# A change to a kernel

A Trainium2 kernel in raw Bass. Each change is traced through the code before it is run; then its result is given, and at the end why.

## The inputs

From the reference program:

~~~python
kernel_name = 'mk_gnn_resnorm_d2_gnn_r64_b9f274'
~~~

The reference program's inputs, by name, type and shape:

~~~text
x: float32 [100000, 128]
src: int32 [25000]
dst: int32 [25000]
edge_attr_3: float32 [25000, 3]
L0_gnn_W1: float32 [128, 131]
L0_gnn_b1: float32 [128]
L0_gnn_W2: float32 [128, 256]
L1_gnn_Wq: float32 [3, 128, 128]
L1_gnn_bq: float32 [3, 128]
L1_gnn_Wk: float32 [3, 128, 128]
L1_gnn_bk: float32 [3, 128]
L1_gnn_Wv: float32 [3, 128, 128]
L1_gnn_bv: float32 [3, 128]
L1_gnn_Ws: float32 [3, 128, 128]
L1_gnn_bs: float32 [3, 128]
~~~

## The kernel

This version passes the check below. Parts that the changes do not touch are left out, as marked.

~~~python
import numpy as np
import concourse.bass as bass
from concourse import mybir
from concourse.alu_op_type import AluOpType as ALU
from contextlib import ExitStack
FP32 = mybir.dt.float32
BF16 = mybir.dt.bfloat16
I32 = mybir.dt.int32
U8 = mybir.dt.uint8
ACT = mybir.ActivationFunctionType
N_NODES, N_EDGES, D = 100000, 25000, 128
P = 128
J = 4
T = P * J
NT = -(-N_EDGES // T)
NC = NT * J
NS = NC * P
HC = NC // 2
LAYERS = 3
DENSE_TILES = -(-N_NODES // T)
UNROLL = 4
FIRST = -UNROLL
SPLIT = 96
SKIP_AT = LAYERS * (D + 1)
LAST_AT = SKIP_AT + LAYERS * D
NBIAS = LAST_AT + D
ATTRS = 4
TERMS = 9 * ATTRS
ROWS = 96
BIG = 1.0e30
EPS = 1e-5
SKIP = 1.0e6
def iterations_end(last):
    return UNROLL * -(-(NT + last + 1) // UNROLL)
SRC_LAST, DST_LAST, A_LAST, B_LAST = 7, 7, 4, 7
SRC_NODES = FIRST
DST_NODES = SRC_NODES + iterations_end(SRC_LAST) - FIRST
FIX = 3
GROUPS = (8, 8, 8, 8, 8, 5, 4)
NG = len(GROUPS)
GROUP_FIRST = [sum(GROUPS[:g]) for g in range(NG + 1)]
GC = J * max(GROUPS)
MASKS = 7
LAG = max(GROUPS) + 6
LAYER_END = [NT + LAG + 3] * (LAYERS - 1) + [NT + 6]
NODE_EVERY = [4] * (LAYERS - 1) + [1]
def layer_nodes(l):
    return [i for i in range(FIRST, LAYER_END[l]) if i % NODE_EVERY[l] == 0]
LAYER_NODES = [DST_NODES + iterations_end(DST_LAST) - FIRST + sum(len(layer_nodes(k)) for k in range(l)) for l in range(LAYERS)]
def group_of(i, phase):
    g = [g for g in range(NG) if i == GROUP_FIRST[g + 1] - 1 + phase]
    return g[0] if g else None
def gnn_program(nc, x, xsrc_idx, xdst_idx, slot_ids, dst_pad, wT, w1a, w1b, w2a, w2b,
                wqT, wkT, bq, wv, bv, ws, bs, bs_col, which_part, out):
    ctx = ExitStack()
    with ctx:
        def sb(name, shape, dt=FP32):
            return ctx.enter_context(nc.sbuf_tensor(name, shape, dt))
        def pb(name, shape=(P, 512), dt=FP32):
            return ctx.enter_context(nc.psum_tensor(name, list(shape), dt))
        def sem(name):
            return ctx.enter_context(nc.semaphore(name))
        U = [nc.dram_tensor(f"u{l}", (2 * NS, D), FP32).ap() for l in range(LAYERS)]
        msg_d = nc.dram_tensor("msg_d", (NS, D), FP32).ap()
        hs_d = nc.dram_tensor("hs_d", (NS, D), FP32).ap()
        map_d = nc.dram_tensor("map_d", (N_NODES, 1), FP32).ap()
        found_d = nc.dram_tensor("found_d", (NT, P, J), FP32).ap()
        srcslot_d = nc.dram_tensor("srcslot_d", (NT, P, J), I32).ap()
        scat_d = nc.dram_tensor("scat_d", (NT, P, J), I32).ap()
        attr_d = nc.dram_tensor("attr_d", (3 * ATTRS, NS), BF16).ap()
        seg_d = nc.dram_tensor("seg_d", (NC, 2 * P), U8).ap()
        lanes_d = nc.dram_tensor("lanes_d", (NC, MASKS * P), FP32).ap()
        link_d = nc.dram_tensor("link_d", (3, 2 * NC), FP32).ap()
        cross_d = nc.dram_tensor("cross_d", (1, 2 * NC), FP32).ap()
        tail_d = nc.dram_tensor("tail_d", (1, NS), BF16).ap()
        fix_d = [nc.dram_tensor(f"fix_d{l}", (FIX, NC * (D + 1)), BF16).ap() for l in range(LAYERS)]
        ident = sb("ident", [P, P])
        one = sb("one", [1, P])
        which = sb("which", [TERMS, 3])
# ... lines 80 to 125 left out
        def phase(name, shape, dt=FP32):
            return shared.enter_context(nc.sbuf_tensor(name, shape, dt))
# ... lines 128 to 182 left out
        NODE_STEPS, OUT_STEPS = 6, 4
        Z_STEP, Y_STEP, X1_STEP = 1, 2, 5
        block = ctx.enter_context(nc.Block())
        def pipeline(eng, step, last, nodes_from=None, every=1, nodes_until=None, back=10, flat=False):
            end, block = iterations_end(last), UNROLL * every
            def node_at(i):
                if nodes_from is None or i % every or (nodes_until is not None and i >= nodes_until):
                    return None
                return nodes_from + (i - FIRST) // every
            def stages(i):
                edge = [0 <= i - s < NT for s in range(-2, back + 1)]
                n = node_at(i - i % every)
                return edge + [n is not None and 0 <= n - s < DENSE_TILES for s in range(-3, 11)]
            def run(i, known, turn=0):
                n = node_at(known)
                if n is None:
                    node = (0, 0, lambda s: False)
                else:
                    node = (turn * UNROLL + n, n % UNROLL, lambda s: 0 <= n - s < DENSE_TILES)
                step(i, known % UNROLL, lambda s: 0 <= known - s < NT, node)
# ... lines 203 to 207 left out
            while i < end:
                blocks = 0
                while i + block * (blocks + 1) <= end and all(
                        stages(k) == stages(i) for k in range(i + block * blocks, i + block * (blocks + 1))):
                    blocks += 1
# ... lines 213 to 221 left out
        def settle(eng):
            eng.sem_inc(s_passed, 1)
        def after(eng, chain, n):
            if not (isinstance(n, int) and n <= 0):
                eng.wait_ge(chain, n)
        def count(base, t, k=1):
            return t * k + (base + k)
        def slot_count(base, t, u, ring, by=16):
            return (t - u) * (by // ring) + (base + by)
        def node_slots(ring, u):
            return 16 * len(range(u, DENSE_TILES, ring))
        def in_slot(ring, u, phases, by=16):
            return by * phases * len(range(u, NT, ring))
        def bias_rows(at, n, copies):
            return biases[:, at:at + n].unsqueeze(1).broadcast_to([SPLIT, copies, n])
        def node_row(t):
            return t * T if not isinstance(t, int) else min(t * T, N_NODES - T)
        def rows_of(a, r0):
            return a[bass.ds(r0, T), :].rearrange("(p j) f -> p j f", p=P)
        def step_at(i, step):
            return i * NODE_STEPS + (step - NODE_STEPS)
        def node_load(sp, i, u, on):
            if on(-2):
                t, k = i + 2, (u + 2) % 4
                if not isinstance(t, int) or t >= 4:
                    sp.wait_ge(dve_node, step_at(t - 3, Y_STEP))
                sp.dma_start(xr[:, k], rows_of(x, node_row(t))).then_inc(x_in[k], 16)
        def node_store(sp, i, u, on):
            if on(9):
                t, k = i - 9, (u - 9) % 2
                sp.wait_ge(act_out, count(0, t))
                if isinstance(t, int) and t == DENSE_TILES - 1:
                    sp.wait_ge(o_out[1 - k], node_slots(2, 1 - k))
                sp.dma_start(rows_of(out, node_row(t)), ob[:, k]).then_inc(o_out[k], 16)
        def node_pe(pe, i, u, on, y_bank=1):
# ... lines 257 to 266 left out
            def h3():
                if on(6):
                    t, k = i - 6, (u - 6) % 2
                    pe.wait_ge(act_h2T, count(0, t))
                    pe.wait_ge(act_x1T, count(0, min(i - 4, DENSE_TILES - 1) if isinstance(i, int) else i - 4))
                    if on(7) and not on(4):
                        pe.wait_ge(dve_node, step_at(i - 1, Z_STEP if y_bank == 1 else 2))
                    nc.tensor.matmul(bank[2][:, :].rearrange("p (j f) -> p j f", j=J), parts[:, :],
# ... lines 275 to 279 left out
            def y():
                if on(1):
                    t, k = i - 1, (u - 1) % 2
                    pe.wait_ge(act_xT, count(0, t))
                    if on(6) and y_bank == 1:
                        pe.wait_ge(act_h2T, count(0, i - 6))
                    elif on(2):
                        pe.wait_ge(dve_node, step_at(i - 1, Y_STEP))
                    for j in range(J):
                        mm = nc.tensor.matmul(bank[y_bank][:, j * P:(j + 1) * P], xT[:, k, j * P:(j + 1) * P], w2a_s[:, :],
                                              start=True, stop=True)
                    mm.then_inc(pe_y, 1)
            for part in (h3, y) if y_bank == 1 else (y, h3):
                part()
            if on(4):
                t, k = i - 4, u % 2
                pe.wait_ge(act_x1T, count(0, t))
                pe.wait_ge(act_xT, count(0, min(i, DENSE_TILES - 1) if isinstance(i, int) else i))
                if on(5) and not on(0):
                    pe.wait_ge(act_h1T, count(0, t - 1))
                nc.tensor.matmul(bank[0][:, :], ws_s[:, 0, :], x1T[:, k, :], start=True, stop=True).then_inc(pe_h1, 1)
# ... lines 301 to 310 left out
            if on(5):
                t, k = i - 5, (u - 5) % 2
                pe.wait_ge(act_h1T, count(0, t))
                pe.wait_ge(dve_node, step_at(min(i, DENSE_TILES) if isinstance(i, int) else i, Y_STEP))
                if on(6) and (y_bank != 1 or not on(1)):
                    pe.wait_ge(act_h2T, count(0, t - 1))
                nc.tensor.matmul(bank[1][:, :], ws_s[:, 1, :], h1T[:, k, :], start=True, stop=True).then_inc(pe_h2, 1)
        def node_x(act, i, u, on):
            if on(0):
                t, k = i, u % 2
                act.wait_ge(pe_xT, count(0, t))
                if on(2):
                    act.wait_ge(pe_y, count(0, t - 2))
                nc.scalar.activation(xT[:, k, :], bank[0][:, :], ACT.Copy).then_inc(act_xT, 1)
# ... lines 325 to 347 left out
        def node_out(act, i, u, on):
            if on(8):
                t, k = i - 8, u % 2
                act.wait_ge(dve_node, step_at(i - 1, 5))
                if on(10):
                    act.wait_ge(o_out[k], slot_count(0, t - 2, k, 2))
                for j in range(J):
                    op = nc.scalar.activation(ob[:, k, j, :], zb[:, u % 4, j, :], ACT.Identity,
                                              scale=ri[:, u % 4, 0, j:j + 1], bias=fbias[:, u % 4, j:j + 1])
                op.then_inc(act_out, 1)
        def passed(dve, chain, at):
            after(dve, chain, at)
            dve.sem_inc(chain, 1)
        def sums(dve, rows, chain, at):
            after(dve, chain, at)
            for src, st in rows:
                for j in range(J):
                    op = nc.vector.bn_stats(st[:, j, :], src[:, j, :])
            op.then_inc(chain, 1)
        def means(dve, rows, chain, at):
            dve.wait_ge(chain, at)
            settle(dve)
            for st, m in rows:
                for j in range(J):
                    op = nc.vector.bn_aggr(m[:, j, :], st[:, j, :])
            op.then_inc(chain, 1)
        def root(variance, r, done):
            nc.scalar.activation(r, variance, ACT.Sqrt, bias=eps_s[:, 0:1]).then_inc(done, 1)
        def minus_mean(out, m, inv):
            return nc.vector.scalar_tensor_tensor(out, m[:, :, 0], -1.0, inv, ALU.mult, ALU.mult)
        def before(on):
            return slice(0 if on(7) else 1, 2 if on(2) else 1)
        def has_sums(on):
            return on(1) or on(6)
        def had_sums(on):
            return on(2) or on(7)
        def node_zy(dve, i, u, on, y_bank=1):
# ... lines 385 to 388 left out
            def z(n):
                if on(6):
                    dve.wait_ge(pe_z, count(0, i - 6))
                    if on(10):
                        dve.wait_ge(act_out, count(0, i - 10))
                    nc.vector.tensor_tensor(zb[:, (u - 6) % 4], bank[2][:, :].rearrange("p (j f) -> p j f", j=J),
                                            x1[:, (u - 6) % 4], ALU.add).then_inc(dve_node, 1)
                else:
                    passed(dve, dve_node, n)
            def y(n):
                if on(1):
                    dve.wait_ge(pe_y, count(0, i - 1))
                    nc.vector.scalar_tensor_tensor(yb[:, (u - 1) % 2], bank[y_bank][:, :].rearrange("p (j f) -> p j f", j=J), 0.0,
                                                   xr[:, (u - 1) % 4], ALU.max, ALU.add).then_inc(dve_node, 1)
                else:
                    passed(dve, dve_node, n)
            for n, part in enumerate((z, y) if y_bank == 1 else (y, z)):
                part(at + n)
        def node_inv(dve, i, u, on):
            at = step_at(i, 0)
            if had_sums(on):
                dve.wait_ge(act_root, count(0, i - 2))
                nc.vector.reciprocal(ri[:, (u - 7) % 4, before(on)], rs[:, before(on)]).then_inc(dve_node, 1)
            elif has_sums(on):
                passed(dve, dve_node, at + 2)
        def node_sums(dve, i, u, on):
            at = step_at(i, 0)
            if has_sums(on):
                sums(dve, [(zb[:, (u - 6) % 4], stat[:, 0])] * on(6) + [(yb[:, (u - 1) % 2], stat[:, 1])] * on(1), dve_node, at + 2)
            elif had_sums(on):
                passed(dve, dve_node, at + 3)
# ... lines 420 to 432 left out
        def node_means(dve, i, u, on):
            at, r = step_at(i, 0), u % 2
            if has_sums(on):
                means(dve, [(stat[:, 0], mv[:, r, 0])] * on(6) + [(stat[:, 1], mv[:, r, 1])] * on(1), dve_node, at + 4)
            elif had_sums(on):
                passed(dve, dve_node, at + 5)
        def edge_inv(dve, s, k, i, u, on, chain, at, roots):
            if on(s + 1):
                dve.wait_ge(edge_root, count(roots, i - s - 1))
                nc.vector.reciprocal(eri[:, (u - s - 1) % 2], ers[:, :]).then_inc(chain, 1)
            elif on(s):
                passed(dve, chain, at + k)
        def edge_sums(dve, s, k, i, u, on, chain, at, src):
            if on(s):
                sums(dve, [(src, estat)], chain, at + k)
            elif on(s + 1):
                passed(dve, chain, at + k + 1)
        def edge_means(dve, s, k, i, u, on, chain, at):
            if on(s):
                means(dve, [(estat, emv[:, (u - s) % 2])], chain, at + k + 2)
            elif on(s + 1):
                passed(dve, chain, at + k + 3)
        def edge_minus_mean(dve, s, k, i, u, on, chain, at):
            r = (u - s - 1) % 2
            if on(s + 1):
                dve.wait_ge(chain, at + k + 1)
                minus_mean(ebias[:, r], emv[:, r], eri[:, r]).then_inc(chain, 1)
            elif on(s):
                passed(dve, chain, at + k + 2)
        def edge_rows(a, t, base=0):
            return a[bass.ds(t * T + base, T), :].rearrange("(j p) f -> p j f", p=P)
        i_in = [sem(f"i_in{k}") for k in range(4)]
        seg_in = [sem(f"seg_in{k}") for k in range(4)]
        hr_in = [sem(f"hr_in{k}") for k in range(3)]
        fix_in = [sem(f"fix_in{k}") for k in range(2)]
        s_cols, s_fixd, s_fixout, s_fixbias, s_segout = (sem(n) for n in ("s_cols", "s_fixd", "s_fixout", "s_fixbias", "s_segout"))
# ... lines 469 to 498 left out
        def seg_rows(t):
            return seg_d[bass.ds(t * J, J), :].rearrange("c e -> (c e)").unsqueeze(0).broadcast_to([P, J * 2 * P])
        def chunk_rows(v):
            return v.rearrange("p (j f) -> p j f", j=J)
        def wait_all(eng, pairs):
            for s, n in pairs:
                eng.wait_ge(s, n)
        node_end = [(o_out[k], node_slots(2, k)) for k in range(2)]
        prep_end = [(attr_io, 32), (terms_clear, 2), (parts_ready, 2), (s_w, 176), (consts_ready, 2), (s_scout, 16), (s_mapset, 16),
                    (masks_ready, 1)]
        src_end = ([(q[k], in_slot(2, k, 1)) for q in S_out for k in range(2)]
                   + [(m_out[k], in_slot(4, k, 1, 64)) for k in range(4)] + [(s_lanes, 176)])
        dst_end = [(q[k], in_slot(2, k, 1)) for q in (e1_out, f_out) for k in range(2)] + [(act_hT, NT)]
        def layer_end(l):
            done = [(ah_out[k], in_slot(4, k, l + 1)) for k in range(4)] + [(a_v, NT * (l + 1)), (soft_dve, 6 * NG * (l + 1))]
            if l == LAYERS - 1:
                return done + node_end
            return (done + [(e1_out[k], in_slot(2, k, l + 2)) for k in range(2)]
                    + [(b_v[1], 4 * NT * (l + 1)), (relu_ready, NT * (l + 1))])
        def layer_steps(l, step):
            n = LAYER_NODES[l]
            for i in range(FIRST, LAYER_END[l]):
                on = [0 <= i - s < NT for s in range(-8, 80)]
                if i % NODE_EVERY[l]:
                    step(i, lambda s: on[s + 8], (0, 0, lambda s: False))
                else:
                    seen = [0 <= n - s < DENSE_TILES for s in range(-8, 20)]
                    step(i, lambda s: on[s + 8], (n, n % UNROLL, lambda s: seen[s + 8]))
                    n += 1
        def soft_count(l, g, step, steps):
            return (l * NG + g) * steps + step
        def tile_group(t):
            return max(g for g in range(NG) if GROUP_FIRST[g] <= t)
        def chunks_of(g):
            return GROUP_FIRST[g] * J, GROUPS[g] * J
        def select(t, k, segs, done):
            c = ordcol[:, bass.ds(t * J, J)].unsqueeze(2).broadcast_to([P, J, P])
            nc.vector.tensor_tensor(sel[:, k], segs[:, :, 0, :], c, ALU.is_equal).then_inc(done, 1)
        def carry(dve, t, k, segs, j, ps, chain, at, weight=None, linked=None):
            after(dve, chain, at + j)
            before = g1T[:, k, j * P - 1:j * P] if j else g1T[:, 1 - k, T - 1:T]
            if isinstance(t, int) and t == 0 and j == 0:
                before = zcol[:, :]
            if weight is not None:
                nc.vector.tensor_tensor(carry_col[:, :], before, weight, ALU.mult).then_inc(s_vl, 1)
                linked[0] += 1
                dve.wait_ge(s_vl, linked[0])
                before = carry_col[:, :]
            nc.vector.scalar_tensor_tensor(g1T[:, k, j * P:(j + 1) * P], segs[:, j, 1, :],
                                           before, ps[:, j * P:(j + 1) * P], ALU.mult, ALU.add).then_inc(chain, 1)
        def group_weight(t, j):
            return carry_w[:, GROUP_FIRST.index(t):GROUP_FIRST.index(t) + 1] if t and j == 0 and t in GROUP_FIRST else None
        def chunk_major(shift):
            return bass.AP(dst_pad.tensor, shift, [[P, HC], [HC * P, 2], [1, P]])
# ... lines 553 to 561 left out
        def _(sp):
# ... lines 563 to 619 left out
                    t, k = i - 6, u % 2
                    sp.wait_ge(s_a[4], count(0, t))
                    settle(sp)
                    sp.dma_start(edge_rows(U[1], t, NS), r1[:, k]).then_inc(S_out[2][k], 16)
                if on(7):
                    t, k = i - 7, (u - 7) % 2
                    sp.wait_ge(s_a[6], count(0, t))
                    settle(sp)
                    sp.dma_start(edge_rows(U[2], t, NS), r2[:, k]).then_inc(S_out[3][k], 16)
                node_store(sp, *node)
            pipeline(sp, src_step, SRC_LAST, SRC_NODES)
            wait_all(sp, src_end)
            sp.dma_start(cross2_b[:, :, :].rearrange("p c k -> p (c k)"), cross_d.broadcast_to([P, 2 * NC])).then_inc(cross_in, 16)
            def dst_step(i, u, on, node):
                node_load(sp, *node)
                if on(-2):
                    t, k = i + 2, (u + 2) % 4
                    if not isinstance(t, int) or t >= 4:
                        sp.wait_ge(tg_in[k], slot_count(0, t - 4, k, 4, 128))
                        settle(sp)
                    sp.dma_start(gi[:, k, :], xdst_idx[bass.ds(t, 1)].rearrange("o p j -> p (o j)")).then_inc(
                        gi_in[k], 16)
                    sp.dma_start(gm[:, k, :], xsrc_idx[bass.ds(t, 1)].rearrange("o p j -> p (o j)")).then_inc(
                        gi_in[k], 16)
                    if not isinstance(t, int) or t >= 4:
                        sp.wait_ge(t_e[1], count(0, t - 4))
                        settle(sp)
                    sp.dma_start(rr[:, k], edge_rows(msg_d, t)).then_inc(rows_in[k], 16)
                if on(-1):
                    t, k = i + 1, (u + 1) % 4
                    if not isinstance(t, int) or t >= 4:
                        sp.wait_ge(t_v[1], count(0, t - 4, 4))
                        settle(sp)
                    sp.dma_start(seg[:, k], seg_rows(t)).then_inc(seg_in[k], 16)
                if on(2):
                    t, k, k4 = i - 2, u % 2, (u - 2) % 4
                    sp.wait_ge(tg_in[k4], slot_count(0, t, k4, 4, 128))
                    settle(sp)
                    sp.dma_start(found_d[bass.ds(t, 1)].rearrange("o p j -> p (o j)"), found[:, k, :]).then_inc(
                        f_out[k], 16)
                if on(7):
                    t, k = i - 7, (u - 7) % 2
                    sp.wait_ge(edge_ready, count(0, t))
                    settle(sp)
                    sp.dma_start(edge_rows(U[0], t), e1[:, k]).then_inc(e1_out[k], 16)
                if isinstance(i, int) and i == NT + 3:
                    wait_all(sp, [(f_out[k], in_slot(2, k, 1)) for k in range(2)])
                    sp.dma_start(logit_c[:, :].rearrange("p (t j) -> p t j", j=J),
                                 found_d.rearrange("t p j -> p t j")).then_inc(s_fd, 16)
                if isinstance(i, int) and i == NT + 5:
                    sp.wait_ge(s_fc, 3)
                    sp.dma_start(srcslot_d.rearrange("t p j -> p t j"),
                                 idx_all[:, :].rearrange("p (t j) -> p t j", j=J)).then_inc(s_fo, 16)
                node_store(sp, *node)
            pipeline(sp, dst_step, DST_LAST, DST_NODES)
            wait_all(sp, dst_end)
            sp.wait_ge(s_fo, 16)
            def slots_in(t, k):
                sp.dma_start(gi[:, k, :], srcslot_d[bass.ds(t, 1)].rearrange("o p j -> p (o j)")).then_inc(gi_in[k], 16)
            for l in range(LAYERS):
                slots_in(0, 0)
                slots_in(1, 1)
                sp.wait_ge(terms_clear, 4)
                sp.dma_start(fixes[0:FIX].rearrange("p k (j f) -> p (k j) f", j=J),
                             biases[0:SPLIT:32, l * (D + 1):(l + 1) * (D + 1)].unsqueeze(1).broadcast_to([FIX, 2 * J, D + 1])
                             ).then_inc(s_fixbias, 16)
                sp.wait_ge(s_fixd, 2 * (l + 1))
                for n in range(FIX):
                    sp.dma_start(bass.AP(fix_d[l].tensor, n * NC * (D + 1), [[D + 1, HC], [HC * (D + 1), 2], [1, D + 1]]),
                                 fixparts[:, n]).then_inc(s_fixout, 16)
                sp.wait_ge(s_fixout, 16 * FIX * (l + 1))
                def layer_step(i, on, node, l=l):
                    b0, fused = l * NT, l < LAYERS - 1
                    node_load(sp, *node)
                    if on(-2):
                        t, k = i + 2, (i + 2) % 4
                        if t >= 4:
                            sp.wait_ge(ag_in[k], slot_count(in_slot(4, k, l, 64), t - 4, k, 4, 64))
                        if t >= 2:
                            slots_in(t, k)
                    if on(0):
                        t, k = i, i % 2
                        if t >= 2:
                            sp.wait_ge(a_e, count(b0, t - 2))
                        sp.dma_start(ends[FIX:2 * FIX, k, :], tail_d[:, t * T:(t + 1) * T].broadcast_to([FIX, T])).then_inc(
                            fix_in[k], 16)
                        sp.dma_start(fixes[FIX:2 * FIX, k, :], fix_d[l][:, t * J * (D + 1):(t + 1) * J * (D + 1)]).then_inc(
                            fix_in[k], 16)
                    if on(2):
                        t, k = i - 2, (i - 2) % 4
                        sp.wait_ge(ag_in[k], slot_count(in_slot(4, k, l, 64), t, k, 4, 64))
                        sp.dma_start(edge_rows(hs_d, t), er[:, k, :, 0:D]).then_inc(ah_out[k], 16)
                    g = group_of(i, 2)
                    if g is not None:
                        c, n = chunks_of(g)
                        if l or g:
                            sp.wait_ge(soft_dve, soft_count(l, g, 0, 6))
                        sp.dma_start(lanes[0:n].rearrange("c m e -> c (m e)"), lanes_d[c:c + n, :]).then_inc(lanes_in, 16)
                        sp.dma_start(links[:, :, 1:2 * n + 1], link_d[:, 2 * c:2 * (c + n)].unsqueeze(0)).then_inc(lanes_in, 16)
                    if fused and on(LAG - 3):
                        t = i - LAG + 3
                        sp.wait_ge(ah_out[t % 4], slot_count(in_slot(4, t % 4, l), t, t % 4, 4))
                        if t >= 3:
                            sp.wait_ge(b_e[0], count(b0, t - 3))
                        sp.dma_start(hr[:, t % 3], edge_rows(hs_d, t)).then_inc(hr_in[t % 3], 16)
                    if fused and on(LAG - 2):
                        t = i - LAG + 2
                        if t >= 4:
                            sp.wait_ge(b_v[1], count(4 * b0, t - 4, 4))
                        sp.dma_start(bseg[:, t % 4], seg_rows(t)).then_inc(seg_in[t % 4], 16)
                    if fused and on(LAG + 2):
                        t = i - LAG - 2
                        sp.wait_ge(b_rows, count(b0, t))
                        sp.dma_start(edge_rows(U[l + 1], t), e1[:, t % 2]).then_inc(e1_out[t % 2], 16)
                    node_store(sp, *node)
                layer_steps(l, layer_step)
                wait_all(sp, layer_end(l))
            def out_step(i, u, on, node):
                l = LAYERS - 1
                b0 = l * NT
                if on(-1):
                    t, k = i + 1, (i + 1) % 4
                    if t >= 4:
                        sp.wait_ge(b_e[0], count(b0, t - 4))
                    sp.dma_start(er[:, k, :, 0:D], edge_rows(hs_d, t)).then_inc(rows_in[k], 16)
                    if t >= 4:
                        sp.wait_ge(b_v[1], count(4 * b0, t - 4, 4))
                    sp.dma_start(bseg[:, k], seg_rows(t)).then_inc(seg_in[k], 16)
                if on(0):
                    t, k = i, i % 4
                    if t >= 4:
                        sp.wait_ge(b_z, count(0, t - 4))
                    sp.dma_start(skipr[:, k], edge_rows(U[0], t)).then_inc(skip_in[k], 16)
            pipeline(sp, out_step, B_LAST, flat=True)
            wait_all(sp, [(s_fin[k], in_slot(2, k, 1, 64)) for k in range(2)])
        @block.gpsimd
        def _(gp):
            gp.memset(ident[:, :], 0.0).then_inc(s_id, 1)
            gp.wait_ge(s_id, 1)
            gp.affine_select(out=ident[:, :], in_=ident[:, :], compare_op=ALU.not_equal, fill=1.0, base=0,
                             pattern=[[-1, P]], channel_multiplier=1).then_inc(s_id, 1)
            gp.memset(one[:, :], 1.0).then_inc(s_id, 1)
            gp.memset(zcol[:, :], 0.0).then_inc(s_id, 1)
            gp.memset(er[:, :, :, :], 1.0).then_inc(s_id, 1)
            gp.wait_ge(s_id, 5)
            wait_all(gp, prep_end)
            def src_step(i, u, on, node):
                if on(-1):
                    t, k = i + 1, (u + 1) % 4
                    gp.wait_ge(i_in[k], slot_count(0, t, k, 4, 48))
                    if not isinstance(t, int) or t >= 4:
                        gp.wait_ge(s_e[0], count(0, t - 4))
                        gp.wait_ge(s_v[0], (t - 4) * 5 + 1)
                        settle(gp)
                    for j in range(J):
                        gp.indirect_dma_start(er[:, k, j, 0:D], None, x, bass.IndirectOffsetOnAxis(gi[:, k, j:j + 1], 0)
                                              ).then_inc(g_in[k], 16)
                    for j in range(J):
                        gp.indirect_dma_start(map_d, bass.IndirectOffsetOnAxis(gm[:, k, j:j + 1], 0), slotv[:, k, j:j + 1],
                                              None, bounds_check=N_NODES - 1, oob_is_err=False).then_inc(m_out[k], 16)
            pipeline(gp, src_step, SRC_LAST, SRC_NODES)
            wait_all(gp, src_end)
            def dst_step(i, u, on, node):
                if on(1):
                    t, k = i - 1, (u - 1) % 4
                    k2 = (u - 1) % 2
                    gp.wait_ge(gi_in[k], slot_count(0, t, k, 4, 32))
                    if not isinstance(t, int) or t >= 4:
                        gp.wait_ge(t_e[0], count(0, t - 4))
                        gp.wait_ge(t_v[2], (t - 4) * 5 + 1)
                    if not isinstance(t, int) or t >= 2:
                        gp.wait_ge(f_out[k2], slot_count(0, t - 2, k2, 2))
                        settle(gp)
                    for j in range(J):
                        gp.indirect_dma_start(er[:, k, j, 0:D], None, x, bass.IndirectOffsetOnAxis(gi[:, k, j:j + 1], 0)
                                              ).then_inc(tg_in[k], 16)
                        gp.indirect_dma_start(found[:, k2, j:j + 1], None, map_d,
                                              bass.IndirectOffsetOnAxis(gm[:, k, j:j + 1], 0)).then_inc(tg_in[k], 16)
            pipeline(gp, dst_step, DST_LAST, DST_NODES)
            wait_all(gp, dst_end)
            gp.wait_ge(s_fo, 16)
            for l in range(LAYERS):
                def a_step(i, u, on, node, l=l):
                    if on(0):
                        t, k = i, u % 4
                        gp.wait_ge(gi_in[k], slot_count(in_slot(4, k, 1, 32) + in_slot(4, k, l), t, k, 4))
                        if not isinstance(t, int) or t >= 4:
                            gp.wait_ge(a_v, count(l * NT, t - 4))
                            gp.wait_ge(ah_out[k], slot_count(in_slot(4, k, l), t - 4, k, 4))
                            settle(gp)
                        for j in range(J):
                            gp.indirect_dma_start(er[:, k, j, 0:D], None, U[l],
                                                  bass.IndirectOffsetOnAxis(gi[:, k, j:j + 1], 0)).then_inc(ag_in[k], 16)
                pipeline(gp, a_step, A_LAST, back=6)
                wait_all(gp, layer_end(l))
            def out_step(i, u, on, node):
                if on(7):
                    t, k = i - 7, (u - 7) % 4
                    k2 = (u - 7) % 2
                    gp.wait_ge(bi_in[k], slot_count(0, t, k, 4))
                    gp.wait_ge(edge_ready, count(NT, t))
                    settle(gp)
                    for j in range(J):
                        gp.indirect_dma_start(out, bass.IndirectOffsetOnAxis(gi[:, k, j:j + 1], 0), e1[:, k2, j, :],
                                              None, bounds_check=N_NODES - 1, oob_is_err=False).then_inc(s_fin[k2], 16)
            pipeline(gp, out_step, B_LAST)
            wait_all(gp, [(s_fin[k], in_slot(2, k, 1, 64)) for k in range(2)])
        @block.tensor
        def _(pe):
            pe.wait_ge(s_id, 5)
            pe.wait_ge(s_w, 176)
            pe.wait_ge(consts_ready, 2)
# ... lines 832 to 843 left out
            def src_step(i, u, on, node):
# ... lines 845 to 892 left out
                if on(5):
                    t, k = i - 5, (u - 5) % 2
                    pe.wait_ge(s_a[3], count(0, t))
                    pe.wait_ge(s_a[0], count(0, min(i, NT - 1) if isinstance(i, int) else i))
                    if on(6) and not on(0):
                        pe.wait_ge(s_a[4], count(0, t - 1))
                    for j in range(J):
                        mm = nc.tensor.transpose(bank[3][:, j * P:(j + 1) * P], g1T[:, k, j * P:(j + 1) * P], ident[:, :])
                    mm.then_inc(s_e[5], 1)
                    pe.wait_ge(s_a[1], count(0, min(i - 1, NT - 1) if isinstance(i, int) else i - 1))
                    if on(6) and not on(1):
                        pe.wait_ge(s_a[5], count(0, t - 1))
                    nc.tensor.matmul(bank[4][:, :], ws_s[:, 1, :], g1T[:, k, :], start=True, stop=True).then_inc(s_e[6], 1)
                if on(6):
                    t, k = i - 6, u % 2
                    pe.wait_ge(s_a[5], count(0, t))
                    pe.wait_ge(s_v[0], (min(i - 1, NT - 1) if isinstance(i, int) else i - 1) * 5 + 1)
                    if on(7) and not on(1):
                        pe.wait_ge(s_a[6], count(0, t - 1))
                    for j in range(J):
# ... lines 913 to 957 left out
            for l in range(LAYERS):
# ... lines 959 to 965 left out
                def layer_step(i, on, node, l=l, b0=b0):
                    fused = l < LAYERS - 1
                    g = group_of(i, 3)
                    if g is not None:
# ... lines 970 to 991 left out
                    if on(2):
                        t, k = i - 2, i % 2
                        pe.wait_ge(fix_in[k], slot_count(in_slot(2, k, l, 32), t, k, 2, 32))
                        if t:
                            pe.wait_ge(a_v, count(b0, t - 1))
# ... lines 997 to 1003 left out
                        mm.then_inc(a_e, 1)
                    if fused and on(LAG + 1):
                        t = i - LAG - 1
                        if t:
                            pe.wait_ge(b_rows, count(b0, t - 1))
                        nc.tensor.matmul(bank[6][:, :], ws_s[:, l, :], hT[:, t * T:(t + 1) * T], start=True, stop=False)
                        pe.wait_ge(b_v[1], count(b0 * 4, t, 4))
                        nc.tensor.matmul(bank[6][:, :], wv_s[:, l, :], g1T[:, t % 2, :], start=False, stop=True).then_inc(b_e[1], 1)
                    if fused and on(LAG):
                        t = i - LAG
                        pe.wait_ge(b_scaled, count(b0, t))
                        pe.wait_ge(b_v[0], count(b0, t))
# ... lines 1016 to 1021 left out
                    node_pe(pe, *node)
                    if fused and on(LAG + 1):
                        t = i - LAG - 1
                        pe.wait_ge(relu_ready, count(b0, t))
                        for j in range(J):
# ... lines 1027 to 1064 left out
        def _(act):
            def edge_out(k, y):
                for j in range(J):
                    op = nc.scalar.activation(e1[:, k, j, :], y[:, j, :], ACT.Identity,
                                              scale=eri[:, k, j:j + 1], bias=ebias[:, k, j:j + 1])
                op.then_inc(edge_ready, 1)
            def scale_rows(rows, t):
                for j in range(J):
                    op = nc.scalar.activation(rows[:, j, 0:D], rows[:, j, 0:D], ACT.Identity,
                                              scale=alpha_c[:, t * J + j:t * J + j + 1], bias=zcol[:, 0:1])
                op.then_inc(b_scaled, 1)
# ... lines 1076 to 1084 left out
                act.dma_start(bass.AP(link_d.tensor, n * 2 * NC, [[2, HC], [2 * HC, 2], [1, 2]]), linkc[:, :, n, :]
                              ).then_inc(s_lanes, 16)
            act.dma_start(bass.AP(cross_d.tensor, 0, [[2, HC], [2 * HC, 2], [1, 2]]), crossc[:, :, :]).then_inc(s_lanes, 16)
            wait_all(act, prep_end)
            def src_step(i, u, on, node):
                if on(0):
                    act.wait_ge(s_e[0], count(0, i))
                    if on(2):
                        act.wait_ge(s_e[2], count(0, i - 2))
                    nc.scalar.activation(seT[:, u % 2, :], bank[3][:, :], ACT.Copy).then_inc(s_a[0], 1)
                node_x(act, *node)
                node_act(act, *node)
                if on(2):
                    act.wait_ge(s_v[0], (i - 1) * 5)
                    root(emv[:, u % 2, :, 1], ers[:, :], edge_root)
                if on(1):
                    t, k = i - 1, (u - 1) % 2
                    act.wait_ge(s_e[1], count(0, t))
                    if on(3):
                        act.wait_ge(S_out[0][k], slot_count(0, t - 2, k, 2))
                    nc.scalar.activation(mrow[:, k], chunk_rows(bank[4][:, :]), ACT.Relu).then_inc(s_a[1], 1)
                if on(3):
                    t, k = i - 3, (u - 3) % 2
                    act.wait_ge(s_e[3], count(0, t))
                    if on(5):
                        act.wait_ge(s_e[4], count(0, t - 2))
                    nc.scalar.activation(e1T[:, k, :], bank[6][:, :], ACT.Copy).then_inc(s_a[2], 1)
                if on(4):
                    t, k = i - 4, u % 2
                    act.wait_ge(s_e[4], count(0, t))
                    if on(6):
                        act.wait_ge(s_e[6], count(0, t - 2))
                    nc.scalar.activation(g1T[:, k, :], bank[7][:, :], ACT.Relu, bias=bscol_s[:, 0:1]).then_inc(s_a[3], 1)
                if on(5):
                    t, k = i - 5, (u - 5) % 2
                    act.wait_ge(s_e[5], count(0, t))
                    if on(7):
                        act.wait_ge(S_out[2][k], slot_count(0, t - 2, k, 2))
                    nc.scalar.activation(r1[:, k], chunk_rows(bank[3][:, :]), ACT.Copy).then_inc(s_a[4], 1)
                    act.wait_ge(s_e[6], count(0, t))
                    if on(7):
                        act.wait_ge(s_e[7], count(0, t - 2))
                    nc.scalar.activation(g2T[:, k, :], bank[4][:, :], ACT.Relu, bias=bscol_s[:, 1:2]).then_inc(s_a[5], 1)
                if on(6):
                    t, k = i - 6, u % 2
                    act.wait_ge(s_e[7], count(0, t))
                    if on(8):
                        act.wait_ge(S_out[3][k], slot_count(0, t - 2, k, 2))
                    nc.scalar.activation(r2[:, k], chunk_rows(bank[5][:, :]), ACT.Copy).then_inc(s_a[6], 1)
            pipeline(act, src_step, SRC_LAST, SRC_NODES)
            wait_all(act, src_end)
            def dst_step(i, u, on, node):
                if on(2):
                    t, k = i - 2, u % 2
                    act.wait_ge(t_e[0], count(0, t))
                    if on(4):
                        act.wait_ge(t_e[2], count(0, t - 2))
                    nc.scalar.activation(eT[:, k, :], bank[3][:, :], ACT.Copy).then_inc(act_eT, 1)
                node_x(act, *node)
                if on(5):
                    act.wait_ge(t_v[2], (i - 4) * 5)
                    root(emv[:, (u - 5) % 2, :, 1], ers[:, :], edge_root)
                node_act(act, *node)
                if on(6):
                    t, k = i - 6, u % 2
                    act.wait_ge(t_v[2], (i - 5) * 5 + 4)
                    if on(8):
                        act.wait_ge(e1_out[k], slot_count(0, t - 2, k, 2))
                        act.wait_ge(t_e[3], count(0, t - 2))
                    edge_out(k, ey[:, (u - 6) % 4])
                if on(7):
                    t = i - 7
                    act.wait_ge(t_e[3], count(0, t))
                    nc.scalar.activation(hT[:, bass.ds(t * T, T)], bank[7][:, :], ACT.Copy).then_inc(act_hT, 1)
            pipeline(act, dst_step, DST_LAST, DST_NODES)
            wait_all(act, dst_end)
            for l in range(LAYERS):
                b0 = l * NT
                def layer_step(i, on, node, l=l, b0=b0):
                    fused = l < LAYERS - 1
                    if fused and on(LAG + 2):
                        t, k = i - LAG - 2, (i - LAG) % 2
                        act.wait_ge(b_e[2], count(b0, t))
                        if t >= 2:
                            act.wait_ge(e1_out[k], slot_count(in_slot(2, k, l + 1), t - 2, k, 2))
                        nc.scalar.activation(e1[:, k], chunk_rows(bank[6][:, :]), ACT.Copy).then_inc(b_rows, 1)
                    node_x(act, *node)
                    node_act(act, *node)
                    g = group_of(i, 3)
                    if g is not None:
                        c, n = chunks_of(g)
                        act.wait_ge(soft_dve, soft_count(l, g, 1, 6))
                        nc.scalar.activation(lane_e[0:n, :], lane_e[0:n, :], ACT.Exp).then_inc(soft_act, 1)
                    g = group_of(i, 4)
                    if g is not None:
                        c, n = chunks_of(g)
                        act.wait_ge(soft_dve, soft_count(l, g, 3, 6))
                        nc.scalar.activation(row_x[:, 0:2 * n + 1], row_x[:, 0:2 * n + 1], ACT.Exp).then_inc(soft_act, 1)
                    if fused and on(LAG + 1):
                        t = i - LAG - 1
                        act.wait_ge(b_e[1], count(b0, t))
                        nc.scalar.activation(hT[:, t * T:(t + 1) * T], bank[6][:, :], ACT.Relu,
                                             bias=bsv_s[:, l:l + 1]).then_inc(relu_ready, 1)
                    if fused and on(LAG - 1):
                        t = i - LAG + 1
                        act.wait_ge(hr_in[t % 3], slot_count(in_slot(3, t % 3, l), t, t % 3, 3))
                        act.wait_ge(soft_dve, soft_count(l, tile_group(t), 6, 6))
                        scale_rows(hr[:, t % 3], t)
                layer_steps(l, layer_step)
                wait_all(act, layer_end(l))
            def out_step(i, u, on, node):
                b0 = (LAYERS - 1) * NT
                if on(0):
                    t, k4 = i, i % 4
                    act.wait_ge(rows_in[k4], slot_count(in_slot(4, k4, 1), t, k4, 4))
                    scale_rows(er[:, k4], t)
                if on(4):
                    t, k = i - 4, u % 4
                    if not isinstance(t, int) or t >= 4:
                        act.wait_ge(s_fin[k % 2], slot_count(0, t - 4, k % 2, 2, 64))
                        settle(act)
                    act.dma_start(gi[:, k, :], scat_d[bass.ds(t, 1)].rearrange("o p j -> p (o j)")).then_inc(bi_in[k], 16)
                if on(5):
                    act.wait_ge(b_v[2], (i - 4) * OUT_STEPS)
                    root(emv[:, (u - 5) % 2, :, 1], ers[:, :], edge_root)
                if on(6):
                    t, k = i - 6, u % 2
                    act.wait_ge(b_v[2], (i - 5) * OUT_STEPS + 3)
                    if on(8):
                        act.wait_ge(s_fin[k], slot_count(0, t - 2, k, 2, 64))
                    edge_out(k, zr[:, (u - 6) % 4])
            pipeline(act, out_step, B_LAST, flat=True)
        @block.vector
        def _(dve):
            steps = [0]
            def link(op):
                steps[0] += 1
                op.then_inc(s_vl, 1)
                dve.wait_ge(s_vl, steps[0])
            nc.vector.memset(eps_s[:, :], EPS)
            nc.vector.memset(minus[:, :], -1.0).then_inc(consts_ready, 1)
            nc.vector.memset(w1b_s[:, :], 0.0).then_inc(terms_clear, 1)
            nc.vector.memset(wt[:, :, :], 0.0).then_inc(terms_clear, 1)
            dve.wait_ge(terms_clear, 2)
            link(nc.vector.memset(parts[:, :], 0.0))
            for k in range(0, SPLIT, 32):
                nc.vector.memset(parts[k:k + 1, :], 1.0)
            dve.wait_ge(s_w, 176)
            dve.wait_ge(consts_ready, 1)
            for l in range(LAYERS):
                op = nc.vector.tensor_scalar(bq_wide[:, l * SPLIT:(l + 1) * SPLIT], minus[:, 0:SPLIT], 0.0, bq_s[:, l:l + 1],
                                             ALU.mult, ALU.add)
            op.then_inc(consts_ready, 1)
            dve.wait_ge(s_seg, 64)
            link(nc.vector.tensor_tensor(va[:, :, :], di[:, :, :], dp[:, :, :], ALU.not_equal))
            link(nc.vector.tensor_tensor(last[:, :, :], di[:, :, :], dn[:, :, :], ALU.not_equal))
            link(nc.vector.tensor_scalar(notstart, va[:, :, :], -1.0, 1.0, ALU.mult, ALU.add))
            link(nc.vector.tensor_scalar(notlast, last[:, :, :], -1.0, 1.0, ALU.mult, ALU.add))
            link(nc.vector.tensor_scalar(nb, va[:, :, :], -BIG, None, ALU.mult))
            for k in range(2):
                link(nc.vector.tensor_tensor_scan(vb[:, k, :], va[:, k, :], va[:, k, :], 0.0, ALU.add, ALU.max))
            link(nc.vector.tensor_copy(ordb[:, :, :], vb[:, :, :]))
            link(nc.vector.tensor_scalar(firstb[:, :, :], vb[:, :, :], 0.0, None, ALU.is_equal))
            for k in range(2):
                link(nc.vector.tensor_tensor_scan(vc[:, k, ::-1], notlast[:, k, ::-1], notlast[:, k, ::-1], 1.0, ALU.mult, ALU.mult))
            link(nc.vector.tensor_copy(tailb[:, :, :], vc[:, :, :]))
            link(nc.vector.scalar_tensor_tensor(vd[:, :, :], notlast, SKIP, di[:, :, :], ALU.mult, ALU.add))
            nc.vector.tensor_tensor(bsv_s[:, :], bscol_s[:, :], bvcol_s[:, :], ALU.add).then_inc(ord_ready, 1)
            dve.wait_ge(s_wt, 1)
            for l in range(LAYERS):
                nc.vector.tensor_copy(a_s[:, l, :], bank[l][:, 0:D + 1])
                op = nc.vector.tensor_copy(bias_raw[:, l * (D + 1):(l + 1) * (D + 1)], bank[3 + l][0:SPLIT, 0:D + 1])
            op.then_inc(s_wt, 1)
            dve.wait_ge(s_b, 32)
            link(nc.vector.tensor_copy(bias_raw[:, LAST_AT:], bias_raw[:, LAST_AT - D:LAST_AT]))
            link(nc.vector.tensor_tensor(bias_raw[:, SKIP_AT:LAST_AT], bias_raw[:, SKIP_AT:LAST_AT],
                                         bias_rest[:, 0:LAYERS * D], ALU.add))
            link(nc.vector.tensor_copy(biases[:, :], bias_raw))
            link(nc.vector.tensor_tensor(bias_rest, bias_raw, biases[:, :], ALU.subtract))
            nc.vector.tensor_copy(biases[32:64, :], bias_rest[32:64, :])
            link(nc.vector.tensor_copy(biases[64:96, :], bias_rest[64:96, :]))
            link(nc.vector.tensor_tensor(bias_raw[64:96, :], bias_rest[64:96, :], biases[64:96, :], ALU.subtract))
            link(nc.vector.tensor_copy(biases[64:96, :], bias_raw[64:96, :]))
            dve.wait_ge(s_wt, 3)
            link(nc.vector.tensor_copy(ordcol[:, :], bank[0][:, 0:NC]))
            nc.vector.tensor_copy(idx_all[:, :], bank[2][:, 0:NC]).then_inc(scat_ready, 1)
            dve.wait_ge(attr_io, 32)
            link(nc.vector.tensor_copy(attr_parts[:, 0], attr_raw))
            link(nc.vector.tensor_tensor(attr_rest, attr_raw, attr_parts[:, 0], ALU.subtract))
            link(nc.vector.tensor_copy(attr_parts[:, 1], attr_rest))
            link(nc.vector.tensor_tensor(attr_raw, attr_rest, attr_parts[:, 1], ALU.subtract))
            nc.vector.tensor_copy(attr_parts[:, 2], attr_raw).then_inc(parts_ready, 1)
            link(nc.vector.tensor_copy(w1b_s[0:TERMS, :], w1b_rows))
            link(nc.vector.tensor_scalar(w1b_part, w1b_s[0:TERMS, :], which[:, 0:1], None, ALU.mult))
            for n in (1, 2):
                link(nc.vector.tensor_tensor(w1b_rest, w1b_rows, w1b_s[0:TERMS, :], ALU.subtract))
                link(nc.vector.tensor_copy(w1b_rows, w1b_rest))
                link(nc.vector.tensor_copy(w1b_s[0:TERMS, :], w1b_rows))
                link(nc.vector.scalar_tensor_tensor(w1b_part, w1b_s[0:TERMS, :], which[:, n:n + 1], w1b_part, ALU.mult, ALU.add))
            nc.vector.tensor_copy(w1b_s[0:TERMS, :], w1b_part).then_inc(parts_ready, 1)
            link(nc.vector.tensor_scalar(firstm, vb[:, :, :], 0.0, None, ALU.is_equal))
            link(nc.vector.tensor_tensor(tailm, vc[:, :, :], firstm, ALU.mult))
            link(nc.vector.tensor_tensor(tailm, vc[:, :, :], tailm, ALU.subtract))
            link(nc.vector.tensor_tensor(inner, firstm, tailm, ALU.add))
            link(nc.vector.tensor_scalar(inner, inner, -1.0, 1.0, ALU.mult, ALU.add))
            link(nc.vector.tensor_scalar(nbl, last[:, :, :], -BIG, None, ALU.mult))
            link(nc.vector.tensor_copy(linkc[:, :, 0, 0:1], notstart[:, :, 0:1]))
            link(nc.vector.tensor_tensor(linkc[:, :, 0, 1:2], vb[:, :, P - 1:P], va[:, :, 0:1], ALU.is_equal))
            link(nc.vector.tensor_scalar(linkc[:, :, 1, :], linkc[:, :, 0, :], -1.0, BIG, ALU.add, ALU.mult))
            link(nc.vector.memset(linkc[:, :, 2, 0:1], 1.0))
            link(nc.vector.tensor_scalar(linkc[:, :, 2, 1:2], linkc[:, :, 0, 1:2], -1.0, 1.0, ALU.mult, ALU.add))
# ... lines 1296 to 1334 left out
            def dst_step(i, u, on, node):
                chain, at = t_v[2], (i - 4) * 5
                def add_carry(j):
                    if on(2):
                        carry(dve, i - 2, u % 2, seg[:, (u - 2) % 4], j, bank[4 + 2 * (u % 2)], t_v[1], (i - 2) * 4)
# ... lines 1340 to 1368 left out
                edge_means(dve, 4, 1, i, u, on, chain, at)
                if isinstance(i, int) and i == NT + 4:
                    dve.wait_ge(s_fd, 16)
                    nc.vector.tensor_scalar(alpha_c[:, :], slot_all[:, :], float(NS + 1), None, ALU.add).then_inc(s_fc, 1)
# ... lines 1373 to 1384 left out
            for l in range(LAYERS):
# ... lines 1386 to 1398 left out
                def layer_step(i, on, node, l=l, b0=b0):
                    fused = l < LAYERS - 1
                    g = group_of(i, 6)
                    if g is not None:
# ... lines 1403 to 1405 left out
                        dve.wait_ge(soft_dve, soft_count(l, g, 6, 6))
                    if fused and on(LAG - 1):
                        t = i - LAG + 1
                        dve.wait_ge(seg_in[t % 4], slot_count(in_slot(4, t % 4, l + 1), t, t % 4, 4))
                        if t >= 2:
                            dve.wait_ge(b_e[0], count(b0, t - 2))
# ... lines 1412 to 1447 left out
                    if on(2):
                        t, k4 = i - 2, (i - 2) % 4
                        dve.wait_ge(ag_in[k4], slot_count(in_slot(4, k4, l, 64), t, k4, 4, 64))
                        dve.wait_ge(a_e, count(b0, t))
                        if t:
# ... lines 1453 to 1458 left out
                        op.then_inc(a_v, 1)
                    if fused and on(LAG):
                        t = i - LAG
                        dve.wait_ge(b_e[0], count(b0, t))
                        if t >= 2:
# ... lines 1464 to 1495 left out
            def out_step(i, u, on, node):
# ... lines 1497 to 1499 left out
                def add_carry(j):
                    if on(2):
                        t = i - 2
                        carry(dve, t, t % 2, bseg[:, t % 4], j, bank[t % 2], b_v[1], t * 4 + b0 * 4, group_weight(t, j), steps)
                if on(0):
                    dve.wait_ge(seg_in[i % 4], slot_count(in_slot(4, i % 4, l + 1), i, i % 4, 4))
                    if on(2):
                        dve.wait_ge(b_e[0], count(b0, i - 2))
# ... lines 1508 to 1529 left out
def kernel(**inputs):
# ... lines 1531 to 1536 left out
    def tiles(v):
        return _np.ascontiguousarray(v.reshape(NT, J, P).transpose(0, 2, 1))
    src, dst = get["src"], get["dst"]
    fill = _np.zeros(pad, _np.int32)
    arrays = {
# ... lines 1542 to 1550 left out
        "w1b": _np.tile(_np.concatenate([get["L0_gnn_W1"][:, D:].T, get["L0_gnn_b1"][None, :]]), (9, 1)),
# ... lines 1552 to 1565 left out
    for name, a in arrays.items():
        a = _np.ascontiguousarray(a)
        given[f"in_{name}"] = a
        args[name] = nc.dram_tensor(f"in_{name}", a.shape, _mybir.dt.from_np(a.dtype), kind="ExternalInput").ap()
    args["out"] = nc.dram_tensor("out_rows", (N_NODES, D), _mybir.dt.float32, kind="ExternalOutput").ap()
# ... lines 1571 to 1573 left out
~~~

## The check

Each version is built for the chip and then run in the instruction-level simulator with its race detector on. The run must end, and the outputs must be finite and agree with the reference within bounds. A version can fail by a data race, a semaphore race, a deadlock, NaN or inf, wrong values, a read of memory that it has not written, or a refusal by the build. The simulator fills memory that was never written with NaN and refuses most reads of bytes that still belong to an earlier tile. The race detector takes semaphore waits and drains, with what follows from them, as order. Queue order serves between TensorE's matmuls and transposes, except in the row-tile case below; on another engine it does not order a compute instruction's write after an earlier compute instruction's read, whatever the distance. It also counts as data races, when nothing orders them, two engines on one PSUM bank and 32-partition quadrant, reads included; two matmuls from different row tiles of one tiling mode into one bank and quadrant; and two Pool instructions in which different Q7 cores both read or both write the same 16 partitions, the cores being counted from each operand's start partition. A wait on an engine's compute instruction covers its earlier compute instructions. Most reads of SBUF or PSUM bytes last written under another tensor's name are refused, padding included.

## Change 1, to the kernel above

~~~diff
--- before.py
+++ after.py
@@ -722,8 +722,6 @@
                         if t >= 3:
                             sp.wait_ge(b_e[0], count(b0, t - 3))
                         sp.dma_start(hr[:, t % 3], edge_rows(hs_d, t)).then_inc(hr_in[t % 3], 16)
-                    if fused and on(LAG - 2):
-                        t = i - LAG + 2
                         if t >= 4:
                             sp.wait_ge(b_v[1], count(4 * b0, t - 4, 4))
                         sp.dma_start(bseg[:, t % 4], seg_rows(t)).then_inc(seg_in[t % 4], 16)
~~~

### Trace

1. One hunk, in the SP `layer_step`. It removes `if fused and on(LAG - 2):` and `t = i - LAG + 2`. The `b_v[1]` wait and the load of `bseg[:, t % 4]` (semaphore `seg_in[t % 4]`, source `seg_d`) now fall under `on(LAG - 3)` with `t = i - LAG + 3`. No buffer, shape, bank or wait value changes.

2. Constants: T = 512, NT = ceil(25000/512) = 49, LAG = 8 + 6 = 14, `LAYER_END` = 66 for the fused layers 0 and 1. The load of tile t was at i = t + 12 and is now at i = t + 11, behind the `hr` load. `on(11)` indexes `on[19]`, inside the list. Tiles 0 to 48 run at i = 11 to 59, below 66. Each tile is loaded once as before, so the `seg_in` totals are unchanged and match the DVE wait `slot_count(in_slot(4, t % 4, l + 1), t, t % 4, 4)`.

3. Is the slot free when it is overwritten? The wait keeps its form: `count(4 * b0, t - 4, 4)` = 4·b0 + 4(t − 3). In layer 0, t = 4 waits for 4, t = 20 for 68, t = 48 for 180. `carry` adds 1 per chunk, and PE reads tile t as finished at `count(b0 * 4, t, 4)`, so this value means all four carries of tile t − 4. That tile is the previous holder of slot t % 4. The other reader, `select`, is DVE work at `on(LAG - 1)`, ahead of the carry at `on(LAG)`, and a wait on an engine's compute instruction covers its earlier compute instructions. The calls themselves in the DVE `layer_step` are left out. The wait still stands directly before the DMA with the same t.

4. Tiles 0 to 3 have no such wait. For l = 1, SP has passed `wait_all(sp, layer_end(0))`, which holds `(b_v[1], 196)`. For l = 0 it has passed `dst_end`. The allocation of `bseg` is left out. Any buffer that the layer itself is still using at step 11 is also in question at step 12, so the waits skipped need listing.

5. Which waits no longer precede the load of tile t? They are the `b_rows` wait for tile t − 5 and the `node_store` waits at i = t + 11, and the waits of step t + 12 above the old block: `dve_node` for `xr`, `ag_in` for tiles t + 10 (twice), `a_e` for tile t + 10, `soft_dve` for `lanes`, `ah_out` for t + 1, and `b_e[0]` for tile t − 2. Each guards the DMA that follows it. The `b_e[0]` wait for t − 3 remains in the merged block. It already follows PE's wait on `b_v[0]` for tile t − 3, which is later than the tile t − 4 needed in step 3.

6. The source `seg_d` was already read through `seg_rows(t)` in `dst_step`, and no printed line of the layers writes it. The earlier read finds finished data.

7. Can the earlier wait close a cycle? At step i, SP needs the carries of tile i − 15. DVE runs tile t at `on(LAG)`, step t + 14, so this is DVE step i − 1. DVE through step i − 1 waits on `seg_in` for tile i − 13 at most (`t = i - LAG + 1` at step i − 1), which SP issued at step i − 2. It waits on `ag_in` and `a_e` for tile i − 3, and on `b_e[0]` for tile i − 15 from PE step i − 1. That PE step needs `fix_in` for tile i − 3 (SP step i − 3) and `b_scaled` for tile i − 15, whose `hr` load went out at SP step i − 4. Earlier ACT steps need `e1_out` for tiles stored at `on(LAG + 2)` two steps before. All of it comes from SP steps below i. With t = 4: SP step 15 waits for DVE step 14, the carries of tile 0, loaded at step 11. With t = 48: step 59 waits for DVE step 58. Work left out in the group phases waits on `lanes_in`, which SP issues above this block in its own step. The same block already waits on `b_e[0]` for tile i − 14, which is PE step i, a later event.

8. Can a `seg_in` wait be met by the wrong increments? Each slot has its own semaphore, as the Trainium skill, "DMA: Bandwidth & Descriptors", requires for DMAs in flight together. The load of tile t on slot k is issued after tile t − 4's carries, which follow DVE's wait for 16 more on that slot. One DMA per semaphore is in flight. The neighbouring `hr` load uses another buffer and `hr_in`.

9. No certain fault turned up, and the DVE calls left out do not change with this hunk. The riskiest access is the earlier write of `bseg[:, t % 4]`, closed by `sp.wait_ge(b_v[1], count(4 * b0, t - 4, 4))`. Deadlock ranks next and is closed by step 7. The version is expected to pass.

Verdict before the run: it passes the check (chance of passing: 92 in 100).

### Result

The version failed with a semaphore race.

~~~text
SemaphoreRace: Activation (I-19446) waits for semaphore $137 hr_in1 >= 31, which can be met part-way through SP (I-1746) (incremented it to 32): on hardware the wait may pass before all of it has landed.
~~~

## Trying a fix

The wait of 31 is Activation's; 32 is what SP's load brings hr_in1 to. With by = 16 and ring = 3, `by // ring` is 5, so layer 0, t = 4 gives 3·5 + 16 = 31, while tiles 1 and 4 post 32. The shortage grows: t = 48 waits for 256 of 272. Before the change, SP issued `bseg` t − 1 just after `hr` t. DVE's full `seg_in` wait for t − 1 precedes its carry of t − 2, which reaches Activation through `b_e[1]` before `scale_rows` of t; that likely supplied the missing order. The moved load puts `bseg` t − 1 before `hr` t and removes it. The repair needs an exact count at this wait; moving the load back would undo the change. Other printed `slot_count` calls use rings that divide `by`.

~~~diff
--- before.py
+++ after.py
@@ -1186,5 +1186,5 @@
                     if fused and on(LAG - 1):
                         t = i - LAG + 1
-                        act.wait_ge(hr_in[t % 3], slot_count(in_slot(3, t % 3, l), t, t % 3, 3))
+                        act.wait_ge(hr_in[t % 3], in_slot(3, t % 3, l) + 16 * (t // 3 + 1))
                         act.wait_ge(soft_dve, soft_count(l, tile_group(t), 6, 6))
                         scale_rows(hr[:, t % 3], t)
~~~

Each wait now equals all increments of its slot through tile t: 32 at t = 4 and 272 at t = 48 in layer 0, with `in_slot` adding whole earlier layers. The next load of the slot follows `b_e[0]` for t, hence this wait. SP issues the load two steps ahead and needs nothing from this Activation step for it, so no cycle appears. A left-out line that relied on the old DMA order is the remaining risk. Chance of passing: 90 in 100.

The patched version passed the check.

The run confirms that the exact count at this wait removes the race with the load still early; the patched version was not run on a chip. The patch cures the fault, adds no order beyond the load's own completion, and gives up nothing of the change. That the old load order supplied the cover is likely, since it rests partly on left-out lines. No other printed call needs mending.

## Why change 1 failed

The Trainium skill, "DMA: Bandwidth & Descriptors", states that only the full 16 means all data landed, and that an engine's increment lands after its earlier writes. Both loads span 128 partitions and so use all 16 engines; a full count of the later `bseg` load therefore covered the `hr` load before it. On a chip (not run), `scale_rows` could work on stale partitions of `hr`.

The trace in hindsight. Step 8 closed with "The neighbouring `hr` load uses another buffer and `hr_in`" and never evaluated the wait on `hr_in`, although both the call and the helper are printed.

Step 5 listed the waits that no longer precede the moved load. No step asked the reverse: which earlier SP loads a wait on `seg_in` had been covering.

Step 7 miscounts. At DVE step i − 1, `t = i - LAG + 1` gives tile i − 14, issued at SP step i − 3, not "tile i − 13" at "step i − 2". Its finding of no cycle is unaffected. The last sentence of step 5 suggests a cover that the printed lines do not show: in DVE step t + 10 the block at `on(LAG - 1)` for tile t − 3, likely the one that counts `b_v[0]`, stands ahead of the carries of tile t − 4.

To carry over. When a DMA moves earlier among the loads of one issuing engine, work out with numbers the waits on the loads it overtakes, since its completion may have been covering them. Check that a count helper with an integer division, such as `by // ring`, gives the full count through the awaited load for each ring size. A multiple of 16 is not enough: the 256 at t = 48 is one, and it is a whole load short of 272.
